# A change to a kernel

A Trainium2 kernel in raw Bass. Each change is traced through the code before it is run; then its result is given, and at the end why.

## The inputs

From the reference program:

~~~python
kernel_name = 'mk_prb_d1_jaxref_r8_6bbae1'
~~~

The reference program's inputs, by name, type and shape:

~~~text
L0_attn_x: float32 [32, 256, 128]
L0_attn_Wq: float32 [128, 128]
L0_attn_Wk: float32 [128, 128]
L0_attn_Wv: float32 [128, 128]
L0_attn_Wo: float32 [128, 128]
L0_ffn_ln1_w: float32 [128]
L0_ffn_ln1_b: float32 [128]
L0_ffn_in_proj_w: float32 [384, 128]
L0_ffn_in_proj_b: float32 [384]
L0_ffn_out_proj_w: float32 [128, 128]
L0_ffn_out_proj_b: float32 [128]
L0_ffn_ln2_w: float32 [128]
L0_ffn_ln2_b: float32 [128]
L0_ffn_router_w: float32 [8, 128]
L0_ffn_w1: float32 [8, 128, 256]
L0_ffn_w2: float32 [8, 256, 128]
~~~

## The kernel

This version passes the check below. Parts that the changes do not touch are left out, as marked.

~~~python
from contextlib import ExitStack
import concourse.bass as bass
from concourse import mybir
F32 = mybir.dt.float32
BF16 = mybir.dt.bfloat16
F16 = mybir.dt.float16
U32 = mybir.dt.uint32
I32 = mybir.dt.int32
ALU = mybir.AluOpType
ACT = mybir.ActivationFunctionType
AX = mybir.AxisListType
P = 128
NB, NS, E = 32, 256, 128
H = 16
D = E // H
EPS = 1e-5
ST = NS // P
FEAT = D + 1
# ... lines 19 to 22 left out
SHIFT = 3 * FEAT
# ... lines 24 to 29 left out
BLOCK = SLOT + FEAT
VCOLS = SLOT + H * BLOCK
LEAD = 4
PE_AT = dict(half1=0, out=5, merge=7, half0=9, project=13, v=3, shift0=5, x=7, qk=9, shift1=13)
DVE_AT = dict(half1=1, out=5, half0=10, statistics=0, shift1=12, shift0=3)
ACT_AT = dict(shift1=0, copy_out=2, v=3, normalise=5, shift0=6, merged=7, x=7, features=9, output=14)
PE_PV = (6, 11, 15, 2)
TILES = 4
QUAD = 4
SEQ = 32
GPOS = TILES * QUAD
GROUPS = NS // GPOS
TOK = TILES * P
NE, FF = 8, 256
FC = FF // P
MASKED = -1.0e30
H2_TOP, W1_TOP = 2.0 ** 4, 2.0 ** 14
TOPK = 2
COLS = TOPK * TILES
BLK = 512
SUBS = BLK // P
BLOCKS = TOPK * NB * NS // BLK + NE
CAP = NB * NS + BLK
XROWS = NE * (CAP + BLK)
ROWW = E + 1
W2_AT = 2 * FF
# ... lines 56 to 61 stand in the diff
    if not isinstance(b, int):
        return (True,) * 5
    return tuple(0 <= b + d < NB for d in range(-1, 4))
def first_steps(step, before={}):
    for b in range(-3, -1):
        if b in before:
            before[b]()
        step(b, b % 2)
def rest_steps(eng, step):
    for b in range(-1, 3):
        step(b, b % 2)
    with eng.Fori(0, NB // 2 - 4) as i:
        step(2 * i + 3, 1)
        step(2 * i + 4, 0)
    for b in range(NB - 5, NB + 1):
        step(b, b % 2)
def row_head(i):
    return i ^ 1
def leading(b, p, h):
    prev, cur, nxt, prep, norm = present(b)
    if h + LEAD < H:
        return nxt, b + 1, 1 - p, h + LEAD
    return prep, b + 2, p, h + LEAD - H
def group_present(g):
    if not isinstance(g, int):
# ... lines 87 to 99 left out
    def next(self):
        self.count += 1
        return self.count
def attention_and_experts_kernel(nc, x, Wq, Wk, Wv, Wo, ln1_w, ln1_b, in_w_t, in_b, out_w_t, out_b,
                                 ln2_w, ln2_b, router_t, w1, w2, out):
    ctx = ExitStack()
    with ctx:
# ... lines 107 to 115 left out
        bank = [ctx.enter_context(nc.psum_tensor(f"bank{i}", [P, 512], F32)) for i in range(8)]
# ... lines 117 to 120 left out
        quad_scores, seq_bank, head_bank, tail_bank = bank[0:4], bank[4:6], bank[6], bank[7]
# ... lines 122 to 151 left out
        feat = sb("feat", [P, 2, ST * H, FEAT])
# ... lines 153 to 156 left out
        slots = [t[:, :, :, :, 0:SHIFT].rearrange("p a s h (m k) -> p a (s h) m k", k=FEAT) for t in stack]
# ... lines 158 to 170 left out
        out_wT = sb("out_wT", [P, E])
        ob_raw = sb("ob_raw", [P, E])
        ob_row = sb("ob_row", [P, E])
        bv_wide = sb("bv_wide", [P, P])
        ones = sb("ones", [P, P])
        ln1w, ln1b, ln2w, ln2b = (sb(n, [P, 1]) for n in ("ln1w", "ln1b", "ln2w", "ln2b"))
        router = sb("router", [P, NE])
        w1_sb = sb("w1_sb", [P, NE, FF])
# ... lines 179 to 201 left out
        Vexp = sb("Vexp", [P, TILES, H, QUAD, FEAT])
# ... lines 203 to 232 left out
        w1_max = sb("w1_max", [P, 1])
        w1_sum = sb("w1_sum", [P, 1])
# ... lines 235 to 254 left out
        hmid = [[sb(f"hmid{k}_{c}", [P, BLK]) for c in range(FC)] for k in range(2)]
# ... lines 256 to 264 left out
        s_setup = sem("s_setup")
# ... lines 266 to 268 left out
        s_dve = sem("s_dve")
        s_centred = sem("s_centred")
        s_norm_ps = sem("s_norm_ps")
        s_norm = sem("s_norm")
# ... lines 273 to 312 left out
        s_masks = sem("s_masks")
        s_bv_ps = sem("s_bv_ps")
# ... lines 315 to 370 left out
        def _(pool):
# ... lines 372 to 378 left out
            pool.memset(ones[:], 1.0).then_inc(s_ident, 1)
# ... lines 380 to 385 left out
            def attention_scales():
                pool.wait_ge(s_norm, 1)
                pool.tensor_tensor(root[:], norm[:], halves[:], ALU.pow)
                pool.tensor_tensor(unroot[:], norm[:], minus_half[:, 0:2], ALU.pow).then_inc(s_root, 1)
                pool.wait_ge(s_gain, 1)
                pool.tensor_tensor(gain_root[:], gain[:], minus_half[:, 0:1], ALU.pow)
                pool.tensor_tensor(var_scale[:], exp_scale[:], halves[:, 0:1], ALU.pow).then_inc(s_gain_root, 1)
# ... lines 393 to 399 left out
            def features_stack(n, p):
# ... lines 401 to 403 left out
                if isinstance(n, int) and n == 0:
# ... lines 405 to 408 left out
                pool.tensor_tensor(sq[:, :, :, 0:4], sq[:, :, :, 0:4], sq[:, :, :, 4:8],
                                   ALU.add).then_inc(s_pool, 1)
                pool.wait_ge(s_pool, own.next())
                pool.tensor_tensor(sq[:, :, :, 0:2], sq[:, :, :, 0:2], sq[:, :, :, 2:4],
                                   ALU.add).then_inc(s_pool, 1)
                pool.wait_ge(s_pool, own.next())
                pool.tensor_tensor(sq[:, :, :, 0], sq[:, :, :, 0], sq[:, :, :, 1], ALU.add).then_inc(s_pool, 1)
# ... lines 416 to 419 left out
                pool.tensor_copy(parts[p][:, :, 0:FEAT], feat[:].rearrange(flat)).then_inc(s_pool, 1)
# ... lines 421 to 439 left out
                if positive(n):
                    pool.wait_ge(s_h2s, n)
                pool.tensor_tensor(rstd2[:], var2[:], minus_half[:, 0:TILES], ALU.pow).then_inc(s_pool, 1)
                pool.wait_ge(s_pool, own.next())
                pool.tensor_tensor(rbias2[:], minus2[:], rstd2[:], ALU.mult).then_inc(s_rstd2, 1)
            def scatter(n, p, k):
                if k == 0:
                    pool.wait_ge(s_dup, n + 1)
                    pool.wait_ge(s_spot, n + 1)
                    pool.tensor_tensor(spare[:], epsilon[0:1, 0:1], epsilon[0:1, 0:1], ALU.add).then_inc(s_pool, 1)
                    pool.wait_ge(s_pool, own.next())
                for t in range(TILES):
                    j = k * TILES + t
                    pool.indirect_dma_start(token_rows, bass.IndirectOffsetOnAxis(spots[p][:, j:j + 1], 0),
                                            rows[p][:, k, t, :].bitcast(U32), None).then_inc(s_scat[p], 16)
            def add_x(n, p):
                pool.wait_ge(s_xattn, n + 1)
                pool.wait_ge(s_xa[p], n * 32 + (64 - 32 * p))
                if positive(n * 32 - 32 * p):
                    pool.wait_ge(s_accd[p], n * 32 - 32 * p)
                pool.tensor_tensor(acc[p][:], x1[:], xa[p][:], ALU.add).then_inc(s_acc, 1)
            def group_step(g, p):
# ... lines 462 to 467 stand in the diff
                    scales2(g)
                    add_x(g, p)
                if late:
                    scatter(g - 1, 1 - p, 1)
                if ahead:
                    scales(g + 3)
# ... lines 474 to 480 stand in the diff
                        pool.wait_ge(s_yd[k], 16 * ((BLOCKS - k + YBUFS - 1) // YBUFS))
                pool.wait_ge(s_placein[p], n * 8 + (16 - 8 * p))
                if positive(n - 1):
                    pool.wait_ge(s_pr_ps, n - 1)
                pool.tensor_tensor(spare[:], epsilon[0:1, 0:1], epsilon[0:1, 0:1], ALU.add).then_inc(s_pool, 1)
                pool.wait_ge(s_pool, own.next())
                for k in range(TOPK):
                    for st in range(ST):
                        pool.indirect_dma_start(ysel[p][:, k, st, :].bitcast(U32), None, expert_out,
                                                bass.IndirectOffsetOnAxis(place[p][:, st, k:k + 1], 0)
                                                ).then_inc(s_sel[p], 16)
            def add_selected(n, p):
                pool.wait_ge(s_sel[p], n * 32 + (64 - 32 * p))
                pool.tensor_tensor(ysel[p][:, 0], ysel[p][:, 0], ysel[p][:, 1], ALU.add).then_inc(s_ysum, 1)
            def store_blocks():
                pool.wait_ge(s_table, 1)
                for i in range(BLOCKS):
                    at = pool.value_load(table[0:1, 0, i:i + 1], min_val=0, max_val=XROWS - BLK)
                    pool.wait_ge(s_y, i + 1)
                    pool.dma_start(expert_out[bass.ds(at, BLK), :].rearrange("(s p) e -> p s e", p=P),
                                   y_sb[i % YBUFS][:].bitcast(U32)).then_inc(s_yd[i % YBUFS], 16)
            def step(b, p):
# ... lines 503 to 513 left out
            def masks():
                pool.memset(onesb[:], 1.0)
                pool.memset(below[:], 1.0)
                pool.memset(head_mask[:], 1.0).then_inc(s_pool, 1)
                pool.wait_ge(s_pool, own.next())
                pool.affine_select(out=below[:], in_=below[:], compare_op=ALU.is_ge, fill=0.0,
                                   base=-1, pattern=[[1, P]], channel_multiplier=-1)
                pool.affine_select(out=head_mask[:], in_=head_mask[:], compare_op=ALU.is_ge, fill=0.0,
                                   base=0, pattern=[[-D, H]], channel_multiplier=1).then_inc(s_pool, 1)
                pool.wait_ge(s_pool, own.next())
                pool.affine_select(out=head_mask[:], in_=head_mask[:], compare_op=ALU.is_ge, fill=0.0,
                                   base=D - 1, pattern=[[D, H]], channel_multiplier=-1).then_inc(s_pool, 1)
                pool.wait_ge(s_pool, own.next())
                pool.memset(seq_eye[0:SEQ], 0.0).then_inc(s_pool, 1)
                pool.wait_ge(s_pool, own.next())
                pool.affine_select(out=seq_eye[0:SEQ], in_=seq_eye[0:SEQ], compare_op=ALU.not_equal, fill=1.0,
                                   base=0, pattern=[[0, QUAD], [-1, SEQ]], channel_multiplier=1).then_inc(s_pool, 1)
                pool.wait_ge(s_pool, own.next())
                pool.memset(causal[0:SEQ], 0.0).then_inc(s_pool, 1)
                pool.wait_ge(s_pool, own.next())
                pool.affine_select(out=causal[0:SEQ], in_=causal[0:SEQ], compare_op=ALU.is_ge, fill=MASKED,
                                   base=0, pattern=[[0, H], [-1, SEQ]], channel_multiplier=1).then_inc(s_pool, 1)
                pool.wait_ge(s_pool, own.next())
                for e in range(NE):
                    pool.memset(index8[:, :, e:e + 1], float(e))
# ... lines 539 to 544 stand in the diff
                    pool.memset(Vexp[q * SEQ:(q + 1) * SEQ, :, :, q, D:D + 1], 1.0).then_inc(s_vones, 1)
                    pool.wait_ge(s_vones, q + 1)
            run_groups(pool, group_step)
            first_steps(step)
            store_blocks()
            rest_steps(pool, step)
        @block.tensor
        def _(pe):
            def mm(o, l, r, start=True, stop=True):
                return pe.matmul(o, l, r, start=start, stop=stop, skip_group_check=True)
            def half16(m):
                return misc[m][:].bitcast(F16)
            def xn_transposes(n, p):
                pe.wait_ge(s_xn, n + 1)
                if isinstance(n, int) and n == 0:
                    pe.wait_ge(s_spot, GROUPS)
                for st in range(ST):
                    ins = pe.transpose(misc[1][:, st * P:(st + 1) * P], xn[:, st, :], ident[:])
                ins.then_inc(s_xt_ps, 1)
            def project_qk(n, p):
                pe.wait_ge(s_xt, n + 1)
                if isinstance(n, int) and n == 0:
                    pe.wait_ge(s_wqk, 1)
                out = misc[1][:].rearrange("p (a s e) -> p s a e", a=2, s=ST)
                for st in range(ST):
                    ins = mm(out[:, st], xnT[p][:, st * P:(st + 1) * P], wqk[:].rearrange("p a h d -> p a (h d)"))
                ins.then_inc(s_qk_ps, 1)
            def project_v(n, p):
                for st in range(ST):
                    ins = mm(misc[1][:, st * P:(st + 1) * P], xnT[p][:, st * P:(st + 1) * P], wv[:])
                ins.then_inc(s_v_ps, 1)
            def stack_transposes(n, p, k):
                m = half16(0).rearrange("p (a g s t) -> p a g s t", a=2, g=HALF, s=ST)
                if k == 0:
                    pe.wait_ge(s_stack, n + 1)
                    if isinstance(n, int) and n == 0:
# ... lines 581 to 599 left out
            def row_pass(n, p, i, st):
                rows, q = head_rows(row_head(i))
                ins = mm(row_scores[i % 3][:, st * NS:(st + 1) * NS],
# ... lines 603 to 610 left out
            def col_pass(b, p, h, tc):
                rows, q = head_rows(h)
                ins = mm(col_scores[h % 2][:, tc * NS:(tc + 1) * NS],
# ... lines 614 to 616 left out
            def pv(b, p, g):
# ... lines 618 to 621 left out
                for tc in range(ST):
                    for j in range(4):
                        h = 4 * g + j
                        c = SLOT + BLOCK * h - SLOT * side
                        ins = mm(pv_bank[32 * j:32 * j + BLOCK, u * NS:(u + 1) * NS],
# ... lines 627 to 642 left out
            def project_out(b, p):
                if isinstance(b, int) and b == 0:
# ... lines 645 to 648 left out
                for st in range(ST):
                    to = misc[0][:, st * P:(st + 1) * P]
                    mm(to, oT_all[:, st * P:(st + 1) * P], wo[:], stop=False)
                    mm(to, ident[:], base_t[p][:, st], start=False, stop=False)
                    ins = mm(to, ident[:], ysel[p][:, 0, st], start=False)
# ... lines 654 to 660 left out
            def hn_transposes(n):
                pe.wait_ge(s_gxh, n + 1)
                if isinstance(n, int) and n == 0:
# ... lines 664 to 670 left out
            def causal_q(n):
                pe.wait_ge(s_hn, n + 1)
                mm(head_bank[:], in_wT[:, 0:E], hnT[:]).then_inc(s_gq_ps, 1)
            def causal_k(n):
                pe.wait_ge(s_gq, n + 1)
                mm(head_bank[:], in_wT[:, E:2 * E], hnT[:]).then_inc(s_gk_ps, 1)
            def causal_v(n):
                for k in range(2):
                    pe.wait_ge(s_kexp[k], n + 1)
                for t in range(TILES):
                    ins = mm(head_bank[:, t * P:(t + 1) * P], hnT[:, t * P:(t + 1) * P], in_wT[:, 2 * E:3 * E])
                ins.then_inc(s_gv_ps, 1)
            def causal_scores(n):
                for k in range(2):
                    pe.wait_ge(s_kexp[k], n + 1)
                for r in range(QUAD):
                    if positive(n):
                        pe.wait_ge(s_sdiff[r], n)
                    part = slice(r * SEQ, (r + 1) * SEQ)
                    mm(quad_scores[r][:], seq_eye[part].rearrange("k q s -> k (q s)"),
                       causal[part].rearrange("k h t -> k (h t)"), stop=False)
                for t in range(TILES):
                    for q in range(QUAD):
                        c = t * P + q * SEQ
                        for r in range(QUAD):
                            part = slice(r * SEQ, (r + 1) * SEQ)
                            ins = mm(quad_scores[r][q * SEQ:(q + 1) * SEQ, t * P:(t + 1) * P],
                                     gqT[part, c:c + SEQ],
                                     Kexp[part, t * QUAD + q].rearrange("p j t -> p (j t)"), start=False)
                            if t == TILES - 1 and q == QUAD - 1:
                                ins.then_inc(s_sc, 1)
            def causal_pv(n):
                for r in range(QUAD):
                    pe.wait_ge(s_spT[r], n + 1)
                pe.wait_ge(s_vexp, n + 1)
# ... lines 706 to 711 stand in the diff
                        ins = mm(seq_bank[h // 8][t * SEQ:(t + 1) * SEQ, c:c + QUAD * FEAT],
                                 sprobT[:, h // QUAD, QUAD * t + h % QUAD, :],
                                 Vexp[:, t, h].rearrange("p n c -> p (n c)"))
                    if h % 8 == 7:
                        ins.then_inc(s_spv, 1)
            def merged_transposes(n):
                for k in range(2):
                    pe.wait_ge(s_son[k], n + 1)
                if positive(n):
                    pe.wait_ge(s_spot, n)
                else:
                    pe.wait_ge(s_setup, 1)
                for q in range(QUAD):
                    ins = pe.transpose(tail_bank[:, q * P:(q + 1) * P], so_nat[:, q].rearrange("p h d -> p (h d)"),
                                       ident[:])
                ins.then_inc(s_a_ps, 1)
            def causal_out(n):
                pe.wait_ge(s_a, n + 1)
                for t in range(TILES):
                    mm(tail_bank[:, t * P:(t + 1) * P], aT[:, t].rearrange("p n s -> p (n s)"), out_wT[:], stop=False)
                    ins = mm(tail_bank[:, t * P:(t + 1) * P], ident[:], ob_row[:], start=False)
                ins.then_inc(s_pj_ps, 1)
            def h2_transposes(n, p):
                pe.wait_ge(s_h2s, n + 1)
                for t in range(TILES):
                    ins = pe.transpose(tail_bank[:, t * P:(t + 1) * P], rows[p][:, 0, t, 0:E], ident[:])
                ins.then_inc(s_h2_ps, 1)
            def router_logits(n):
                pe.wait_ge(s_h2, n + 1)
                for t in range(TILES):
                    ins = mm(tail_bank[:, t * NE:(t + 1) * NE], hn2T[:, t * P:(t + 1) * P], router[:])
                ins.then_inc(s_lg_ps, 1)
            def ranks(n):
                pe.wait_ge(s_pick, n + 1)
                mm(tail_bank[:, 0:(COLS + 1) * NE], below[:], pick[:].rearrange("p j e -> p (j e)"), stop=False)
                for j in range(COLS):
                    ins = mm(tail_bank[:, (j + 1) * NE:(COLS + 1) * NE].rearrange("p (j e) -> p j e", e=NE), onesb[:],
                             pick[:, j:j + 1, :].broadcast_to([P, COLS - j, NE]), start=False, stop=(j == COLS - 1))
                ins.then_inc(s_rank, 1)
            def group_step(g, p):
# ... lines 752 to 757 stand in the diff
                    causal_pv(g)
                if late:
                    ranks(g - 1)
                if head:
                    causal_scores(g + 1)
                if tail:
                    merged_transposes(g)
                if head:
# ... lines 766 to 772 stand in the diff
                    keep_warm(4)
                if norm:
                    causal_q(g + 2)
# ... lines 776 to 797 stand in the diff
                if i >= 2:
                    pe.wait_ge(s_turned, i - 1)
                for st in range(SUBS):
                    ins = pe.transpose(turn_bank[i % 2][:, st * P:(st + 1) * P], xrow[i % XBUFS][:, st, 0:E], ident[:])
                ins.then_inc(s_turn_ps, 1)
            def expert_up(i):
                pe.wait_ge(s_turned, i + 1)
                w, x = wrow[i % XBUFS], turned[i % 2]
                for c in range(FC):
                    if i >= 1:
                        pe.wait_ge(s_mid, FC * (i - 1) + c + 1)
                    hi, lo = slice(c * P, (c + 1) * P), slice(FF + c * P, FF + (c + 1) * P)
                    mm(up_bank[c][:], w[:, lo], x[:, 0, :], stop=False)
                    mm(up_bank[c][:], w[:, hi], x[:, 1, :], start=False, stop=False)
                    mm(up_bank[c][:], w[:, hi], x[:, 0, :], start=False).then_inc(s_up, 1)
            def expert_down(i):
                pe.wait_ge(s_mid, FC * (i + 1))
                if i >= 2:
                    pe.wait_ge(s_y, i - 1)
                w2 = wrow[i % XBUFS][:, W2_AT:BIAS_AT].bitcast(F32)
                for st in range(SUBS):
                    for c in range(FC):
                        ins = mm(down_bank[i % 2][:, st * P:(st + 1) * P], hmid[i % 2][c][:, st * P:(st + 1) * P],
                                 w2[:, c * E:(c + 1) * E], start=(c == 0), stop=(c == FC - 1))
# ... lines 822 to 835 left out
            def step(b, p):
                prev, cur, nxt, prep, norm = present(b)
                for h in range(H):
# ... lines 839 to 848 left out
                    if h == PE_AT["half1"] and nxt:
                        if isinstance(b, int) and b < 2:
# ... lines 851 to 896 left out
                        pv(b - 1, 1 - p, 3)
                    for g in range(3):
                        if h == PE_PV[g] and cur:
                            pv(b, p, g)
            run_groups(pe, group_step)
            first_steps(step)
            blocks()
            rest_steps(pe, step)
        @block.vector
        def _(dve):
            own = Own()
            def attention_setup():
                dve.wait_ge(s_dma_w, 64)
                dve.tensor_reduce(wqk_mean[:], wqk_raw[:].rearrange("p a h d -> p (a h) d"), AX.X, ALU.add).then_inc(s_dve, 1)
                dve.wait_ge(s_dve, own.next())
                dve.tensor_scalar(wqk_mean[:], wqk_mean[:], 1.0 / D, None, ALU.mult).then_inc(s_dve, 1)
                dve.wait_ge(s_dve, own.next())
                dve.tensor_tensor(wqk[:].rearrange("p a h d -> p (a h) d"),
                                  wqk_raw[:].rearrange("p a h d -> p (a h) d"),
                                  wqk_mean[:].unsqueeze(2).broadcast_to([P, 2 * H, D]),
                                  ALU.subtract).then_inc(s_dve, 1)
                dve.wait_ge(s_dve, own.next())
                wqk_flat = wqk[:].rearrange("p a h d -> p (a h d)")
# ... lines 920 to 930 stand in the diff
                dve.tensor_scalar(gain[:], span[:], (D / (D - 1.0)) ** 2, 1.0, ALU.mult, ALU.max).then_inc(s_dve, 1)
# ... lines 932 to 937 stand in the diff
                dve.tensor_scalar(exp_scale[:], exp_scale[:], 1.0 / D, None, ALU.mult).then_inc(s_scales, 1)
                dve.wait_ge(s_scales, 1)
                for a in range(2):
                    ins = dve.tensor_scalar(wqk[:, a], wqk[:, a], feat_scale[:, a:a + 1], None, ALU.mult)
                ins.then_inc(s_wqk, 1)
            def x_statistics(n, p):
                dve.wait_ge(s_x[p], n * 8 + (16 - 8 * p))
                if positive(n):
                    dve.wait_ge(s_xn, n)
                for st in range(ST):
                    ins = dve.bn_stats(stats[:, st, :], x_in[p][:, st, :])
                ins.then_inc(s_dve, 1)
                dve.wait_ge(s_dve, own.next())
                for st in range(ST):
                    ins = dve.bn_aggr(mv[:, st, :], stats[:, st, :])
                ins.then_inc(s_dve, 1)
                dve.wait_ge(s_dve, own.next())
                dve.tensor_scalar(var_x[:], mv[:, :, 1], EPS, None, ALU.add)
                dve.tensor_scalar(minus_mean[:], mv[:, :, 0], -1.0, None, ALU.mult).then_inc(s_var, 1)
            def half_out(n, p, k):
                dve.wait_ge(s_half_ps[k], n + 1)
                if positive(H * (n - 2) + 8 * k + 8):
                    dve.wait_ge(s_col, H * (n - 2) + 8 * k + 8)
# ... lines 961 to 991 left out
            def group_statistics(n, p):
# ... lines 993 to 1003 left out
                dve.tensor_scalar(gt[:, 0], gmv[:, :, 1], EPS, None, ALU.add)
                dve.tensor_scalar(gt[:, 1], gmv[:, :, 1], 1.0 + EPS, EPS * EPS, ALU.mult, ALU.add)
# ... lines 1006 to 1021 left out
            def causal_normalise(n, k):
                dve.wait_ge(s_spv, 2 * n + k + 1)
                src = seq_bank[k][:, 0:8 * QUAD * FEAT].rearrange("p (h n c) -> p n h c", h=8, n=QUAD)
# ... lines 1025 to 1031 left out
            def make_x1(n, p):
# ... lines 1033 to 1037 left out
                dve.tensor_tensor(x1[:], tail_bank[:].rearrange("p (t e) -> p t e", t=TILES), gxb[p][:],
                                  ALU.add).then_inc(s_xattn, 1)
            def x1_statistics(n):
# ... lines 1041 to 1051 left out
                dve.tensor_scalar(var2[:], mv2[:, :, 1], 1.0 / H2_TOP ** 2, EPS / H2_TOP ** 2, ALU.mult, ALU.add)
                dve.tensor_scalar(minus2[:], mv2[:, :, 0], -1.0, None, ALU.mult).then_inc(s_var2, 1)
            def choose_values(n):
                dve.wait_ge(s_lg_ps, n + 1)
                dve.tensor_copy(logit[:].rearrange("p t e -> p (t e)"), tail_bank[:, 0:TILES * NE]).then_inc(s_dve, 1)
# ... lines 1057 to 1078 left out
            def make_spots(n, p):
                dve.wait_ge(s_le, n + 1)
                dve.tensor_reduce(lsum[:], lexp[:], AX.X, ALU.add)
                dve.wait_ge(s_rank, n + 1)
                dve.tensor_tensor(spot[:], tail_bank[:, 0:COLS * NE].rearrange("p (j e) -> p j e", e=NE),
                                  base[:].unsqueeze(1).broadcast_to([P, COLS, NE]), ALU.add).then_inc(s_dve, 1)
                dve.wait_ge(s_dve, own.next())
                dve.reciprocal(lsum[:], lsum[:])
                dve.tensor_tensor(base[:], base[:], tail_bank[:, COLS * NE:(COLS + 1) * NE], ALU.add)
                dve.tensor_tensor(spot[:], spot[:], pick[:, 0:COLS, :], ALU.mult).then_inc(s_dve, 1)
                dve.wait_ge(s_dve, own.next())
                dve.tensor_tensor(rows[p][:, :, :, E].rearrange("p k t -> p t k"),
                                  lexp[:, :, 0:TOPK], lsum[:].unsqueeze(2).broadcast_to([P, TILES, TOPK]), ALU.mult)
                dve.tensor_reduce(spotf[:], spot[:], AX.X, ALU.add).then_inc(s_dve, 1)
                dve.wait_ge(s_dve, own.next())
                if positive(n * 32 - 32 * p):
                    dve.wait_ge(s_placed[p], n * 64 - 64 * p)
                dve.tensor_copy(spots[p][:], spotf[:]).then_inc(s_spot, 1)
            def group_step(g, p):
                late, tail, head, norm, ahead = group_present(g)
                own.count = 0
                dve.sem_clear(s_dve)
                if tail:
                    score_maxima(g, 1)
                    block_transposes(g, 0)
                if late:
                    make_x1(g - 1, 1 - p)
                    x1_statistics(g - 1)
                if tail:
# ... lines 1108 to 1115 stand in the diff
                    choose_values(g - 1)
                    choose_experts(g - 1)
                if tail:
                    causal_normalise(g, 0)
                if late:
                    make_spots(g - 1, 1 - p)
                if tail:
                    causal_normalise(g, 1)
                if head:
                    score_maxima(g + 1, 0)
                if isinstance(g, int) and g == -2:
# ... lines 1127 to 1135 stand in the diff
                for r in range(1, QUAD):
                    dve.tensor_copy(causal[r * SEQ:(r + 1) * SEQ], causal[0:SEQ])
                    dve.tensor_copy(seq_eye[r * SEQ:(r + 1) * SEQ], seq_eye[0:SEQ])
                dve.memset(pick[:, COLS, :], 0.0)
                dve.tensor_copy(base[:], expert_at[:])
                dve.tensor_scalar(ln2w_top[:], ln2w[:], 1.0 / H2_TOP, None, ALU.mult)
                dve.tensor_copy(bv_wide[:], in_bT[:, 2:3].broadcast_to([P, P]))
                dve.tensor_scalar(ln2w_abs[:], ln2w[:], -1.0, None, ALU.mult)
                dve.tensor_reduce(quad_mask[:], head_mask[:].rearrange("p (r j) -> p j r", r=QUAD), AX.X,
                                  ALU.add).then_inc(s_dve, 1)
# ... lines 1146 to 1152 stand in the diff
                dve.tensor_reduce(w1_scale[:], w1_sb[:].rearrange("p e f -> p (e f)"), AX.X, ALU.min).then_inc(s_dve, 1)
                dve.wait_ge(s_dve, own.next())
                dve.tensor_scalar(w1_scale[:], w1_scale[:], -1.0, None, ALU.mult).then_inc(s_dve, 1)
                dve.wait_ge(s_dve, own.next())
# ... lines 1157 to 1168 stand in the diff
                dve.tensor_scalar(w1_scale[:], w1_scale[:], ln2w[:, 0:1], W1_TOP, ALU.mult, ALU.mult).then_inc(s_dve, 1)
                dve.wait_ge(s_dve, own.next())
                dve.tensor_scalar(wts[:, :, 0:FF], w1_sb[:], w1_scale[:, 0:1], None, ALU.mult).then_inc(s_dve, 1)
                dve.wait_ge(s_dve, own.next())
                dve.scalar_tensor_tensor(out=wts[:, :, FF:2 * FF], in0=w1_sb[:], scalar=w1_scale[:, 0:1],
                                         in1=wts[:, :, 0:FF], op0=ALU.mult, op1=ALU.subtract).then_inc(s_setup, 1)
            def block_table():
                own.count = 0
                dve.sem_clear(s_dve)
                dve.tensor_copy(ending[:], base[0:1, :]).then_inc(s_ending, 1)
                dve.tensor_tensor(count[:], base[0:1, :], expert_at[0:1, :], ALU.subtract)
                dve.memset(number[:, 0:1], 0.0).then_inc(s_dve, 1)
                dve.wait_ge(s_dve, own.next())
                k = 1
                while k < BLOCKS:
                    m = min(k, BLOCKS - k)
                    dve.tensor_scalar(number[:, k:k + m], number[:, 0:m], float(k), None, ALU.add).then_inc(s_dve, 1)
                    dve.wait_ge(s_dve, own.next())
                    k += m
                dve.tensor_scalar(first_row[:], number[:], float(BLK), None, ALU.mult).then_inc(s_dve, 1)
                dve.wait_ge(s_dve, own.next())
                most = NB * NS // BLK
                dve.tensor_tensor(started[:], first_row[:, 0:most].unsqueeze(1).broadcast_to([1, NE, most]),
                                  count[:].unsqueeze(2).broadcast_to([1, NE, most]), ALU.is_lt).then_inc(s_dve, 1)
                dve.wait_ge(s_dve, own.next())
                dve.tensor_reduce(filled[:], started[:], AX.X, ALU.add).then_inc(s_dve, 1)
                dve.wait_ge(s_dve, own.next())
                dve.tensor_scalar(jump[:], filled[:], -float(BLK), float(CAP), ALU.mult, ALU.add)
                dve.tensor_copy(ends[:, 0:1], filled[:, 0:1]).then_inc(s_dve, 1)
                for e in range(1, NE):
                    dve.wait_ge(s_dve, own.next())
                    dve.tensor_tensor(ends[:, e:e + 1], ends[:, e - 1:e], filled[:, e:e + 1], ALU.add).then_inc(s_dve, 1)
# ... lines 1201 to 1204 left out
                dve.tensor_reduce(owner[:], past[:], AX.X, ALU.add)
# ... lines 1206 to 1208 left out
                dve.tensor_reduce(begin[:], past_jump[:], AX.X, ALU.add).then_inc(s_dve, 1)
                dve.wait_ge(s_dve, own.next())
                dve.tensor_scalar(owner[:], owner[:], float(NE - 1), float(P), ALU.min, ALU.mult)
                dve.tensor_tensor(begin[:], first_row[:], begin[:], ALU.add).then_inc(s_dve, 1)
# ... lines 1213 to 1215 left out
            def turn_out(i):
                dve.wait_ge(s_turn_ps, i + 1)
                if i >= 2:
                    dve.wait_ge(s_up, FC * (i - 1))
# ... lines 1220 to 1287 left out
        def _(act):
# ... lines 1289 to 1323 left out
            def v_out(n, p):
                act.wait_ge(s_v_ps, n + 1)
                if isinstance(n, int) and n == 0:
# ... lines 1327 to 1343 left out
            def hn_out(n):
                act.wait_ge(s_hn_ps, n + 1)
                if isinstance(n, int) and n == 0:
# ... lines 1347 to 1356 left out
            def expand_k(n, k):
                act.wait_ge(s_gk_ps, n + 1)
                if isinstance(n, int) and n == 0:
                    act.wait_ge(s_masks, 1)
# ... lines 1361 to 1366 left out
            def expand_v(n):
                act.wait_ge(s_gv_ps, n + 1)
                if isinstance(n, int) and n == 0:
# ... lines 1370 to 1400 left out
            def merged_rows(n):
# ... lines 1402 to 1404 left out
                act.copy(aT[:], tail_bank[:].rearrange("p (n t s) -> p t n s", n=QUAD, t=TILES)).then_inc(s_a, 1)
# ... lines 1406 to 1416 left out
            def h2_out(n):
# ... lines 1418 to 1420 left out
                act.activation(hn2T[:], tail_bank[:], ACT.Identity, bias=ln2b[:, 0:1],
# ... lines 1422 to 1458 left out
            def hidden(i):
# ... lines 1460 to 1462 left out
                for c in range(FC):
                    act.wait_ge(s_up, FC * i + c + 1)
# ... lines 1465 to 1499 left out
        def _(sp):
# ... lines 1501 to 1530 left out
                if positive(n - 1):
                    sp.wait_ge(s_acc, n - 1)
                for q in range(QUAD):
                    sp.dma_start(xa[p][q * SEQ:(q + 1) * SEQ], token(x, n, q)).then_inc(s_xa[p], 16)
            def store_base(n, p):
                sp.wait_ge(s_acc, n + 1)
                for q in range(QUAD):
                    sp.dma_start(token(out_base, n, q), acc[p][q * SEQ:(q + 1) * SEQ]).then_inc(s_accd[p], 16)
            def store_places(n, p):
                sp.wait_ge(s_spot, n + 1)
                with nc.allow_non_contiguous_dma(reason="a token's places, by position"):
                    for q in range(QUAD):
                        for k in range(TOPK):
                            sp.dma_start(places.rearrange("(g t q) b k -> g q k b t", t=TILES, q=QUAD)[n, q, k],
                                         spots[p][q * SEQ:(q + 1) * SEQ, k * TILES:(k + 1) * TILES]
                                         ).then_inc(s_placed[p], 16)
            def group_step(g, p):
                late, tail, head, norm, ahead = group_present(g)
                if ahead:
                    load_x_group(g + 3, 1 - p)
                if isinstance(g, int) and g == -3:
                    load_group_weights()
                if isinstance(g, int) and g == -2:
# ... lines 1554 to 1561 stand in the diff
                    load_x_again(g + 1, 1 - p)
                if late:
                    store_places(g - 1, 1 - p)
                if tail:
                    store_base(g, p)
            def load_group_weights():
                with nc.allow_non_contiguous_dma(reason="the biases, once"):
                    for dst, src in ((in_wT[:], in_w_t), (in_bT[:], in_b.rearrange("(c p) -> p c", p=P)),
                                     (ln1w[:], ln1_w.rearrange("(p a) -> p a", a=1)),
                                     (ln1b[:], ln1_b.rearrange("(p a) -> p a", a=1)),
                                     (ln2w[:], ln2_w.rearrange("(p a) -> p a", a=1)),
                                     (ln2b[:], ln2_b.rearrange("(p a) -> p a", a=1)),
                                     (router[:], router_t), (out_wT[:], out_w_t)):
                        sp.dma_start(dst, src).then_inc(s_group, 16)
            def load_weights():
                with nc.allow_non_contiguous_dma(reason="weights, once"):
                    sp.dma_start(w1_sb[:], w1.rearrange("e h f -> h e f")).then_inc(s_dma_w1, 16)
                    for dst, src in ((wqk_raw[:, 0], Wq.rearrange("e (h d) -> e h d", h=H)),
                                     (wqk_raw[:, 1], Wk.rearrange("e (h d) -> e h d", h=H)),
                                     (ob_raw[:], out_b.rearrange("(a e) -> a e", a=1).broadcast_to([P, E]))):
                        sp.dma_start(dst, src).then_inc(s_dma_w, 16)
                    sp.dma_start(wv[:], Wv).then_inc(s_dma_w, 16)
                    for c in range(FC):
                        at = W2_AT + 2 * c * E
                        sp.dma_start(wts[:, :, at:at + 2 * E].bitcast(F32),
                                     w2.rearrange("e (c f) h -> c f e h", c=FC)[c]).then_inc(s_dma_w2, 16)
# ... lines 1588 to 1620 left out
            def step(b, p):
# ... lines 1622 to 1628 left out
                if norm and not (isinstance(b, int) and b + 4 >= NB):
# ... lines 1630 to 1663 left out
~~~

## The check

Each version is built for the chip and then run in the instruction-level simulator with its race detector on. The run must end, and the outputs must be finite and agree with the reference within bounds. A version can fail by a data race, a semaphore race, a deadlock, NaN or inf, wrong values, a read of memory that it has not written, or a refusal by the build. The simulator fills memory that was never written with NaN and refuses most reads of bytes that still belong to an earlier tile.

## Change 1, to the kernel above

~~~diff
--- before.py
+++ after.py
@@ -56,6 +56,7 @@
 BIAS_AT = W2_AT + 2 * FC * E
 WROW = BIAS_AT + 2 * FC
 XBUFS, YBUFS = 6, 3
+SPARE_AT = 8 * QUAD * FEAT + QUAD
 def positive(count):
     return not isinstance(count, int) or count > 0
 def present(b):
@@ -462,6 +463,8 @@
                 late, tail, head, norm, ahead = group_present(g)
                 own.count = 0
                 pool.sem_clear(s_pool)
+                if isinstance(g, int) and g == -3:
+                    masks()
                 if isinstance(g, int) and g == -1:
                     attention_scales()
                 if tail:
@@ -474,7 +477,7 @@
                 if tail:
                     scatter(g, p, 0)
                 if isinstance(g, int) and g == -3:
-                    masks()
+                    clear_values()
             def gather(n, p):
                 if isinstance(n, int) and n == 0:
                     for k in range(YBUFS):
@@ -539,6 +542,7 @@
                 for e in range(NE):
                     ins = pool.memset(expert_at[:, e:e + 1], float(e * CAP))
                 ins.then_inc(s_ident, 1)
+            def clear_values():
                 pool.memset(Vexp[:], 0.0).then_inc(s_pool, 1)
                 pool.wait_ge(s_pool, own.next())
                 for q in range(QUAD):
@@ -706,6 +710,8 @@
                 if positive(n):
                     for k in range(2):
                         pe.wait_ge(s_son[k], n)
+                if isinstance(n, int) and n == 1:
+                    pe.wait_ge(s_setup, 2)
                 for h in range(H):
                     c = (h % 8) * QUAD * FEAT
                     for t in range(TILES):
@@ -752,6 +758,8 @@
                 late, tail, head, norm, ahead = group_present(g)
                 if head:
                     causal_k(g + 1)
+                if isinstance(g, int) and g == -1:
+                    weight_sums()
                 if late:
                     router_logits(g - 1)
                 if tail:
@@ -766,7 +774,10 @@
                     causal_v(g + 1)
                 if tail:
                     causal_out(g)
-                    keep_warm(4)
+                    if isinstance(g, int) and g == 0:
+                        expert_biases()
+                    else:
+                        keep_warm(4)
                 if norm:
                     hn_transposes(g + 2)
                 if tail:
@@ -776,22 +787,21 @@
                 if tail:
                     keep_warm(4)
                     h2_transposes(g, p)
-                if isinstance(g, int) and g == -1:
-                    expert_setup()
             def keep_warm(times):
                 for i in range(times):
                     mm(seq_bank[0][:], onesb[:], causal[:].rearrange("k h t -> k (h t)"))
-            def expert_setup():
+            def weight_sums():
+                pe.wait_ge(s_masks, 1)
+                mm(tail_bank[:, 2 * E:3 * E], bv_wide[:], out_wT[:])
                 pe.wait_ge(s_centred, 1)
                 mm(tail_bank[:, 0:2 * E], ones[:], wqk_sq[:]).then_inc(s_norm_ps, 1)
-                pe.wait_ge(s_norm, 1)
+            def expert_biases():
                 pe.wait_ge(s_bvw, 1)
-                mm(tail_bank[:, 0:E], bv_wide[:], out_wT[:])
-                mm(tail_bank[:, E:E + 1], ones[:], w1_max[:])
+                mm(seq_bank[0][:, SPARE_AT:SPARE_AT + 1], ones[:], w1_max[:])
                 for e in range(NE):
                     for c in range(FC):
-                        j = E + 1 + e * FC + c
-                        ins = mm(tail_bank[:, j:j + 1], w1_sb[:, e, c * P:(c + 1) * P], ln2b[:, 0:1])
+                        j = SPARE_AT + 1 + e * FC + c
+                        ins = mm(seq_bank[0][:, j:j + 1], w1_sb[:, e, c * P:(c + 1) * P], ln2b[:, 0:1])
                 ins.then_inc(s_bv_ps, 1)
             def turn(i):
                 pe.wait_ge(s_bx[i % XBUFS], 32 * (i // XBUFS + 1))
@@ -920,11 +930,12 @@
                 dve.tensor_tensor(wqk_sq[:], wqk_flat, wqk_flat, ALU.mult).then_inc(s_centred, 1)
             def attention_norms():
                 dve.wait_ge(s_norm_ps, 1)
+                dve.tensor_tensor(ob_row[:], tail_bank[:, 2 * E:3 * E], ob_raw[:], ALU.add)
                 dve.tensor_reduce(norm[:], tail_bank[:, 0:2 * E].rearrange("p (a e) -> p a e", a=2), AX.X,
-                                  ALU.max).then_inc(s_dve, 1)
-                dve.wait_ge(s_dve, own.next())
+                                  ALU.max).then_inc(s_setup, 1)
+                dve.wait_ge(s_setup, 1)
                 dve.tensor_scalar(norm[:], norm[:], float(E), 1.0e-30, ALU.mult, ALU.add).then_inc(s_norm, 1)
-            def attention_scales():
+            def attention_gains():
                 dve.wait_ge(s_root, 1)
                 dve.tensor_tensor(span[:], root[:, 0:1], root[:, 1:2], ALU.mult).then_inc(s_dve, 1)
                 dve.wait_ge(s_dve, own.next())
@@ -932,6 +943,7 @@
                 dve.wait_ge(s_dve, own.next())
                 dve.scalar_tensor_tensor(out=exp_scale[:], in0=span[:], scalar=1.0 / TOP ** 2, in1=gain[:],
                                          op0=ALU.mult, op1=ALU.mult).then_inc(s_gain, 1)
+            def attention_scales():
                 dve.wait_ge(s_gain_root, 1)
                 dve.tensor_scalar(feat_scale[:], unroot[:], gain_root[:, 0:1], TOP, ALU.mult, ALU.mult)
                 dve.tensor_scalar(var_scale[:], var_scale[:], 1.0 / (D - 1), None, ALU.mult)
@@ -1108,8 +1120,15 @@
                     score_maxima(g, 2)
                 if norm:
                     group_statistics(g + 2, p)
+                if isinstance(g, int) and g == -1:
+                    attention_norms()
                 if tail:
                     score_maxima(g, 3)
+                    if isinstance(g, int) and g == 0:
+                        weight_maximum()
+                        attention_scales()
+                    if isinstance(g, int) and g == 1:
+                        bias_columns()
                     for r in range(1, QUAD):
                         block_transposes(g, r)
                 if late:
@@ -1127,9 +1146,9 @@
                     group_setup()
                     attention_setup()
                 if isinstance(g, int) and g == -1:
-                    attention_norms()
+                    attention_gains()
+                if isinstance(g, int) and g == 1:
                     expert_weights()
-                    attention_scales()
             def group_setup():
                 dve.wait_ge(s_group, 16 * 8)
                 dve.wait_ge(s_ident, 3)
@@ -1146,7 +1165,7 @@
                 dve.wait_ge(s_dve, own.next())
                 dve.tensor_scalar(head_bias[:], quad_mask[:], in_bT[:, 1:2], None, ALU.mult)
                 dve.tensor_tensor(ln2w_abs[:], ln2w_abs[:], ln2w[:], ALU.max).then_inc(s_masks, 1)
-            def expert_weights():
+            def weight_maximum():
                 dve.wait_ge(s_masks, 1)
                 dve.wait_ge(s_dma_w1, 16)
                 dve.tensor_reduce(w1_max[:], w1_sb[:].rearrange("p e f -> p (e f)"), AX.X, ALU.max)
@@ -1157,12 +1176,14 @@
                 dve.tensor_tensor(w1_max[:], w1_max[:], w1_scale[:], ALU.max).then_inc(s_dve, 1)
                 dve.wait_ge(s_dve, own.next())
                 dve.tensor_scalar(w1_max[:], w1_max[:], ln2w_abs[:, 0:1], None, ALU.mult).then_inc(s_bvw, 1)
+            def bias_columns():
                 dve.wait_ge(s_bv_ps, 1)
-                dve.tensor_tensor(ob_row[:], tail_bank[:, 0:E], ob_raw[:], ALU.add)
                 dve.tensor_copy(wts[:, :, BIAS_AT:WROW].bitcast(F32),
-                                tail_bank[:, E + 1:E + 1 + NE * FC].rearrange("p (e c) -> p e c", e=NE))
-                dve.tensor_scalar(w1_sum[:], tail_bank[:, E:E + 1], 1.0e-30, None, ALU.add).then_inc(s_setup, 1)
-                dve.wait_ge(s_setup, 1)
+                                seq_bank[0][:, SPARE_AT + 1:SPARE_AT + 1 + NE * FC].rearrange("p (e c) -> p e c", e=NE))
+                dve.tensor_scalar(w1_sum[:], seq_bank[0][:, SPARE_AT:SPARE_AT + 1], 1.0e-30, None,
+                                  ALU.add).then_inc(s_setup, 1)
+            def expert_weights():
+                dve.wait_ge(s_setup, 2)
                 dve.tensor_scalar(up_scale[:], w1_sum[:], 1.0 / (H2_TOP * W1_TOP), None, ALU.mult)
                 dve.reciprocal(w1_scale[:], w1_sum[:]).then_inc(s_dve, 1)
                 dve.wait_ge(s_dve, own.next())
@@ -1554,8 +1575,7 @@
                     load_weights()
                 if isinstance(g, int) and g == 2:
                     clear_ends()
-                if isinstance(g, int) and g == 0:
-                    sp.wait_ge(s_setup, 2)
+                    sp.wait_ge(s_setup, 3)
                     sp.wait_ge(s_dma_w2, 16 * FC)
                     sp.dma_start(weight_rows.rearrange("(e p) c -> p e c", p=P), wts[:].bitcast(U32)).then_inc(s_wput, 16)
                 if head:
~~~

### Trace

1. The hunks, in order.
- `SPARE_AT = 8 * QUAD * FEAT + QUAD` is a new column constant.
- Pool: `masks()` moves to the front of step g=-3. Its `Vexp` part becomes `clear_values()` at the old place.
- PE `causal_pv`: at n==1, a wait for `s_setup` 2.
- PE `group_step`: `weight_sums()` enters at g=-1 after `causal_k`. `expert_biases()` replaces one `keep_warm(4)` at g=0. `expert_setup()` goes.
- `weight_sums` writes `tail_bank` columns 0:384. `expert_biases` writes spare columns of `seq_bank[0]` and raises `s_bv_ps`.
- DVE: `attention_norms` also makes `ob_row` and raises `s_setup`. `attention_scales` is split into `attention_gains` and `attention_scales`.
- DVE: `expert_weights` is split into `weight_maximum` (g=0), `bias_columns` (g=1) and the remainder (end of g=1).
- SP: the `weight_rows` store moves from g=0 to g=2 and waits for `s_setup` 3.

2. The spare columns. E=128 and H=16 give D=8 and FEAT=9, so SPARE_AT = 8*4*9+4 = 292. The maximum sum takes column 292 and the 16 bias columns take 293 to 308. All are below 512 and inside one bank. `causal_pv` fills columns 0 to 287 (`c = (h % 8) * 36`, last 252+36=288). There is no overlap with the attention columns, and the matmul outputs go to fp32 PSUM, which is legal.

3. Pool order. Does moving `masks()` disturb its counts? `own.count = 0` and `sem_clear(s_pool)` precede it, and each increment is paired with `own.next()`. `clear_values` continues that same count later in the step. `seq_eye` and `causal` are simply made earlier, and `Vexp` still announces itself through `s_vones`. This closes as far as the printed lines reach.

4. `weight_sums`. Who writes its operands? `bv_wide` is made in `group_setup` at g=-2, before the increment `s_masks`, and PE waits `s_masks` 1. `out_wT` arrives under `s_group`, on which `group_setup` waits 16*8. `wqk_sq` is announced by `s_centred`. The output occupies columns 256:384 and 0:256 of `tail_bank`, 384 in all. The first matmul carries no increment, but the second does; the Trainium skill's TensorE page states that MATMULs complete in program order, so `s_norm_ps` covers both.

5. `attention_norms`. It reads both column ranges after `s_norm_ps`, and the later instruction raises `s_setup` to 1. The next printed user of `tail_bank` is `merged_transposes(0)`, which takes `pe.wait_ge(s_setup, 1)` in its else branch. That wait covers the bank. `ob_row` is written by the instruction before that increment, and `causal_out(0)` follows the wait on PE.

6. Could the scales deadlock? Pool's `attention_scales` at g=-1 waits `s_norm`, raised at DVE g=-1 after `group_statistics(1)`. It then waits `s_gain`, raised by `attention_gains` at the end of that DVE step. Between them DVE runs `score_maxima(0, 0)`, which needs PE's `causal_scores(0)`, reached after `weight_sums`. Group 0's and group 1's Pool scales were made at g=-3 and g=-2. No printed line closes a cycle. DVE's `attention_scales` at g=0 waits `s_gain_root`, which Pool raises without needing g=0.

7. `weight_maximum` and `expert_biases`. DVE at g=0 raises `s_bvw` before `block_transposes(0, 1..3)`. PE waits for it only after `causal_out(0)`, so there is no cycle. Before it writes `seq_bank[0]`, `merged_transposes(0)` has waited `s_son[k]` 1 for both halves, so the attention results have been consumed by then.

8. Who else writes `seq_bank[0]` between `expert_biases()` and its reader? The PE order at g=0 after the change is: `causal_out(0)`, `expert_biases()`, `hn_transposes(2)`, then under `if tail:` a `keep_warm(4)`, `causal_q(2)`, then under the next `if tail:` another `keep_warm(4)`, then `h2_transposes(0, p)`. Only the first of three `keep_warm` calls was replaced. The helper is `mm(seq_bank[0][:], onesb[:], causal[:]...)` with `start=True`, so it overwrites all 512 columns, 292 to 308 among them. Eight such matmuls follow the bias matmuls at g=0.

9. When does DVE read? `bias_columns()` runs at DVE g=1 and its only wait is `dve.wait_ge(s_bv_ps, 1)`. That increment sits on the last bias matmul, before the eight warm matmuls. Does any earlier DVE wait at g=1 order the read after them? `score_maxima(1, *)` depends on `causal_scores(1)`, issued before `causal_out(0)`. `make_x1(0)` needs `causal_out(0)`, also before them. The second remaining `keep_warm` is followed on PE by `h2_transposes(0)`, whose consumer chain reaches DVE as `s_lg_ps` in `choose_values(0)`, which stands after `bias_columns`. Some waits in `group_statistics` are left out; even a wait on `causal_q(2)` would cover only the first group of four.

10. Does any wait order the warm matmuls after the read? The new `pe.wait_ge(s_setup, 2)` stands in `causal_pv(1)`, at PE g=1, after both remaining g=0 `keep_warm` calls. `keep_warm` itself has no wait. So PE writes columns 292 to 308 while DVE may read them, ordered in neither direction. The Trainium skill's PSUM page also says that a TensorE write and a VectorE read of one bank and quadrant at once collide.

11. What would the read return? Column 292 has t = 292 % 32 = 4, and in each of the four copies of `causal` the rows k<4 hold -1e30. The sum is about 16 * -1e30 = -1.6e31, not a weight bound. If DVE comes late, as is likely after `make_x1` and statistics, `w1_sum` and all biases are these mask sums and the experts' outputs are wrong but probably finite.

12. The remaining places. `expert_weights` waits `s_setup` 2 after `bias_columns` on the same queue. SP's `s_setup` 3 matches three increments: `attention_norms`, `bias_columns` and the low-half weights. `causal_pv(1)` waiting for 2 makes no cycle, since `bias_columns` and the DVE waits before it need from PE only work of g=0 or earlier.

13. Weighing. Steps 8 to 10 give an unordered write and read of the same PSUM columns on every schedule; the wrong values of step 11 are its consequence. With the race detector on, the forecast is that the data race on `seq_bank[0]` is reported first, with wrong values as the second possibility.

Verdict before the run: it fails with a data race (chance of passing: 4 in 100).

### Result

The version failed with a data race.

~~~text
PsumBankConflict: PSUM bank conflict (core 0): DVE READ(bank4) and the earlier PE WRITE(bank4) both use PSUM bank 4, partitions 0-31, and nothing orders them: the earlier instruction is PE instruction #259 and engine DVE is only synchronized with PE instructions through #251.
Prior Instruction I-1859 :  PE Matmult out=[dt.float32@bank4_set:[[512, 128], [1, 512]]] in=[dt.bfloat16@causal_set:[[512, 128], [1, 512]], dt.bfloat16@onesb_set:[[128, 128], [1, 128]]] start_tensor_calc=True stop_tensor_calc=True tile_size=(128, 128) tile_position=(0, 0) 
Current Instruction I-6519 : DVE TensorCopy wait:S[s_bv_ps]>=1 out=[dt.float32@wts_set+512:[[4112, 128], [514, 8], [1, 2]]] in=[dt.float32@bank4_set+293:[[512, 128], [1, 16]]] 
~~~

## Trying a fix

Steps 8 to 10 found this: I-1859, a `keep_warm` matmul on bank4, is PE #259, while `s_bv_ps` synchronizes I-6519, the DVE copy from column 293, only through #251. A repair needs `expert_biases()` after every g=0 warm matmul, before `h2_transposes`.

~~~diff
--- before.py
+++ after.py
@@ -775,8 +775,5 @@
                 if tail:
                     causal_out(g)
-                    if isinstance(g, int) and g == 0:
-                        expert_biases()
-                    else:
-                        keep_warm(4)
+                    keep_warm(4)
                 if norm:
                     hn_transposes(g + 2)
@@ -786,5 +783,8 @@
                     causal_q(g + 2)
                 if tail:
-                    keep_warm(4)
+                    if isinstance(g, int) and g == 0:
+                        expert_biases()
+                    else:
+                        keep_warm(4)
                     h2_transposes(g, p)
             def keep_warm(times):
~~~

`s_bv_ps` now follows both warm groups of g=0, and `s_setup` 2 keeps `causal_pv(1)` behind the DVE read. `expert_biases()` still replaces one `keep_warm(4)`. Its later place adds waits on `hn_transposes(2)` and `causal_q(2)`, which likely need only DVE work before `bias_columns()`; it stays ahead of `h2_transposes`, so no cycle shows. A second fault in left-out users of `s_setup` or `tail_bank` is the main remaining risk, and passing is likelier. Chance of passing: 82 in 100.

The patched version passed the check.

The pass confirms that the sums may follow all warm matmuls of g=0 without a race or deadlock; the patched version was not run on a chip. The patch cures the fault. One `keep_warm(4)` at g=0 is still replaced, now the last; the sums give up their early place. "A repair needs `expert_biases()` after every g=0 warm matmul" is too strong: sums in columns of a bank that no warm matmul writes would also do. The forecast on `hn_transposes(2)` and `causal_q(2)` guessed at left-out lines.

## Why change 1 failed

The deciding rule comes from the message and the Trainium skill's PSUM page: a TensorE write and a VectorE read of one bank and quadrant need an order between them, whatever columns they touch. In the starting kernel the sums lay in `tail_bank`, which `keep_warm` never writes.

A run on the chip could go wrong even without an overlap in time: if the read comes after any of the warm matmuls, the sums are already overwritten (not run).

The trace in hindsight. The forecast was right: the data race came first. Step 8 decided it by listing the PE order at g=0 and finding two `keep_warm(4)` calls left; steps 9 and 10 looked for an order in both directions and found none. Step 9 noted left-out waits in `group_statistics`; the result settles that they do not cover #259. The wrong values of step 11 were not observed, since the run stopped at the race. The `s_setup` 2 wait in `causal_pv(1)` also covers the warm matmuls of g=1, which PE issues after it.

To carry over. When results are moved into spare columns of a PSUM bank, list every other instruction that writes or reads the bank, in whatever columns, filler matmuls included. Check that each by another engine that shares a quadrant with the read is ordered against the read, and that none overwrites the results before it. Issuing such writes before the results, whose semaphore the reader awaits, is one way; making them wait for the read is another.
